# A change to a kernel

A Trainium2 kernel in raw Bass. Each change is traced through the code before it is run; then its result is given, and at the end why.

## The inputs

From the reference program:

~~~python
kernel_name = 'mk_early_fusion_embed_d4_tok_img768_r4_b00562'
~~~

The reference program's inputs, by name, type and shape:

~~~text
x: float32 [16, 3, 84, 84]
x_txt: int32 [16, 77]
L0_tok_conv_w: float32 [192, 3, 16, 16]
L0_tok_conv_b: float32 [192]
L0_tok_pos_table: float32 [1024, 192]
L0_txt_token_embeddings: float32 [50257, 192]
L0_attn_position_embeds: float32 [511, 192]
L0_attn_Wq: float32 [4, 48, 192]
L0_attn_Wk: float32 [4, 48, 192]
L0_attn_bk: float32 [768]
L0_attn_Wv: float32 [4, 48, 48]
L0_attn_bv: float32 [192]
L0_attn_r_kernel: float32 [192, 12, 64]
L0_attn_r_w_bias: float32 [12, 64]
L0_attn_r_r_bias: float32 [12, 64]
L0_attn_Wo: float32 [192, 192]
L0_attn_bo: float32 [192]
L0_attn_gamma: float32 [192]
L0_attn_beta: float32 [192]
L0_ffn_slots: float32 [64, 192]
L0_ffn_scale: float32 [64]
L0_ffn_fc1_weight: float32 [64, 192, 768]
L0_ffn_fc1_bias: float32 [64, 768]
L0_ffn_fc2_weight: float32 [64, 768, 192]
L0_ffn_fc2_bias: float32 [64, 192]
L0_ffn_norm_weight: float32 [192]
L1_attn_ln1_g: float32 [192]
L1_attn_ln1_b: float32 [192]
L1_attn_in_proj_w: float32 [192, 768]
L1_attn_conv_w: float32 [384, 4]
L1_attn_conv_b: float32 [384]
L1_attn_out_proj_w: float32 [384, 192]
L1_attn_ln2_g: float32 [192]
L1_attn_ln2_b: float32 [192]
L1_attn_qkv_w: float32 [192, 576]
L1_attn_qkv_b: float32 [576]
L1_attn_attn_proj_w: float32 [192, 192]
L1_attn_attn_proj_b: float32 [192]
L1_attn_ln3_g: float32 [192]
L1_attn_ln3_b: float32 [192]
L1_attn_ffn1_w: float32 [192, 768]
L1_attn_ffn1_b: float32 [768]
L1_attn_ffn2_w: float32 [768, 192]
L1_attn_ffn2_b: float32 [192]
L1_ffn_router_w: float32 [8, 192]
L1_ffn_w1: float32 [8, 512, 192]
L1_ffn_w2: float32 [8, 192, 512]
L2_attn_w_q: float32 [192, 768]
L2_attn_w_k: float32 [192, 768]
L2_attn_w_v: float32 [192, 768]
L2_attn_w_o: float32 [768, 192]
L2_attn_b_o: float32 [192]
L2_ffn_in_weight: float32 [768, 192]
L2_ffn_in_bias: float32 [768]
L2_ffn_out_weight: float32 [768, 192]
L3_attn_W_qkv: float32 [192, 576]
L3_attn_b_qkv: float32 [576]
L3_ffn_router_w: float32 [8, 192]
L3_ffn_w1: float32 [8, 192, 768]
L3_ffn_b1: float32 [8, 768]
L3_ffn_w2: float32 [8, 768, 192]
L3_ffn_b2: float32 [8, 192]
~~~

## The kernel

This version passes the check below. Parts that the changes do not touch are left out, as marked.

~~~python
from contextlib import ExitStack, contextmanager
import numpy as np
import concourse.bass as bass
from concourse import mybir
F32 = mybir.dt.float32
I32 = mybir.dt.int32
ACT = mybir.ActivationFunctionType
ALU = mybir.AluOpType
AX = mybir.AxisListType
NB = 16
T = 102
NPATCH = 25
# ... lines 13 to 16 left out
TG = GB * T
HEADS = 12
HPU = 3
UPB = HEADS // HPU
TU = HPU * T
FF = 768
FT = FF // 128
NSLOT = 64
NE = 8
# ... lines 26 to 29 left out
RING = 4
# ... lines 31 to 36 left out
TILE = 128
PICKS = 2 * NB
TILES = (2 * NB * T + NE * (TILE - 1)) // TILE
XRING, WRING, YRING, HRING = 4, 5, 4, 2
# ... lines 41 to 47 left out
SBANKS, TBANKS, OBANKS, XBANKS, FBANKS = (0, 1), (2, 3), (4, 5), (6, 7), (2, 3, 6, 7)
# ... lines 49 to 59 left out
    def one(self, name, by=1):
# ... lines 61 to 65 left out
    def bank(self, banks):
        n = self.turns_of_banks.get(banks, 0)
        self.turns_of_banks[banks] = n + 1
        return banks[n % len(banks)]
    def first_banks(self):
        self.turns_of_banks = {}
    def _settle(self, times):
        for name, n in self.turn.items():
            self.total[name] = self.total.get(name, 0) + n * times
        self.turn, self.per, self.turns_of_banks = {}, {}, {}
        self.i = None
    @contextmanager
    def loop(self, engine, times):
        self._settle(1)
        key = (self.who, self.loops)
        self.loops += 1
        self.per = dict(self.notes.get(key, {}))
        with engine.Fori(0, times) as i:
            self.i = i
            yield i
            self.notes[key] = dict(self.turn)
        self._settle(times)
def build(nc, t, out, scratch, flat, notes):
    rows_in = nc.dram_tensor("rows_in", (T * NB, 2 * TILE), F32, kind="Internal").ap()
    rows_out = nc.dram_tensor("rows_out", (2 * T * NB + TILES * TILE, D), F32, kind="Internal").ap()
    ctx = ExitStack()
    with ctx:
        def sb(name, shape, dt=F32):
            return ctx.enter_context(nc.sbuf_tensor(name, shape, dt))
        sem = {}
# ... lines 96 to 104 stand in the diff
        H = sb("H", [T, NB, D])
        XN = sb("XN", [T, GB, D])
        X1 = sb("X1", [T, GB, D])
        XT = sb("XT", [KD, 2, TG])
        QT = sb("QT", [128, 6, TG])
        PB = [sb(f"PB{j}", [T, 4, T]) for j in range(2)]
        PT = [sb(f"PT{j}", [T, 4, T]) for j in range(2)]
        ON = [sb(f"ON{j}", [T, FF]) for j in range(2)]
        OT = [sb(f"OT{j}", [128, 6, T]) for j in range(2)]
        YTB = SLOTS[0:KD + 1, 0:YTC].rearrange("p (k c) -> p k c", k=2)
        YT = YTB[0:KD, :, 0:NSLOT * NB].rearrange("p k (s b) -> p k s b", s=NSLOT)
        Y2T = SLOTS[0:KD, YTC:YTC + 2048].rearrange("p (k s b) -> p k s b", k=2, s=NSLOT)
        XA = SLOTS[0:T, 0:NB * D].rearrange("p (b d) -> p b d", b=NB)
        CT = SLOTS[0:NSLOT, YTC + 2048:YTC + 2048 + NB * T].rearrange("p (b t) -> p b t", b=NB)
        PB.append(ON[1][:, 0:4 * T].rearrange("p (h t) -> p h t", h=4))
        per_slot = lambda buf: buf[:].rearrange("p h t -> p (h t)")[:, 0:GB * NSLOT].rearrange(
            "p (b s) -> p b s", b=GB)
        LG4, CW, DW = per_slot(PT[0]), per_slot(PB[1]), per_slot(PT[1])
        DP = PB[0][0:NSLOT, :, :]
        Y2 = [ON[j][0:NSLOT, 0:D] for j in range(2)]
        flat_of = lambda buf, parts, c0, c1: buf[0:parts].rearrange("p k t -> p (k t)")[:, c0:c1]
        HR = flat_of(QT, 128, 0, FF)
        YR = flat_of(QT, 128, FF, FF + D)
        HS = HT[:, :, 0:128]
        quad1 = lambda buf: buf.rearrange("p (r k f) -> p r k f", r=RING, k=2)
        quad2 = lambda buf: buf.rearrange("p (r f d) -> p r f d", r=RING, f=FT)
# ... lines 131 to 138 stand in the diff
        YO = [flat_kt[:, past + j * D:past + (j + 1) * D] for j in range(YRING)]
        HG = [flat_ht[:, j * FF:(j + 1) * FF] for j in range(HRING)]
        ONEHOT = [buf[0:T, 0:NB * TILE].rearrange("p (b s) -> p b s", b=NB) for buf in (V, flat_ht)]
        WORTH = AREA[0:T, 0:PICKS * 2 * TILES].rearrange("p (j n) -> p j n", j=PICKS)
        REACHED = AREA[0:T, PICKS * 2 * TILES:PICKS * (3 * TILES + 1)].rearrange("p (j n) -> p j n", j=PICKS)
        HIGH = flat_kt[0:T, 0:PICKS * TILES].rearrange("p (j n) -> p j n", j=PICKS)
        XS = [V[:].rearrange("p (b d) -> p b d", b=NB), SLOTS[0:T, 0:NB * D].rearrange("p (b d) -> p b d", b=NB)]
        YB = [WM[0:T, c * NB * D:(c + 1) * NB * D].rearrange("p (b d) -> p b d", b=NB) for c in range(2)]
        def second_weights(n):
            return WM[:, 0:NE * n * D].rearrange("p (e w) -> p e w", e=NE)
        def first_weights(r, n):
            c = r * (FF + FF // 2)
            return SLOTS[:, c:c + n], SLOTS[:, c + n:c + n + n // 2]
        XND = [XN, ON[0][:, 0:GB * D].rearrange("p (b d) -> p b d", b=GB)]
        SL, SL2 = ON[0][0:NSLOT, D:2 * D], ON[1][0:NSLOT, D:2 * D]
        ident = sb("ident", [128, 128])
        ones = sb("ones", [128, 128])
        marked = sb("marked", [1, 8])
        amarked = sb("amarked", [1, 8])
        expo = sb("expo", [128, 2, GB])
        ST = sb("ST", [T, GB, 6])
        MV = sb("MV", [T, GB, 2])
        VE = sb("VE", [T, GB])
# ... lines 162 to 169 left out
        E1 = [QT[0:T, j, 0:NB * NE].rearrange("p (b e) -> p b e", b=NB) for j in range(6)]
# ... lines 171 to 174 left out
        spare = [QT[:, j, NB * NE:TG] for j in range(6)]
# ... lines 176 to 179 left out
        PAST = spare[1][0:T, 0:TILES * NE].rearrange("p (n e) -> p n e", e=NE)
        EXPERT = spare[2][0:T, 0:TILES]
        CHOICE, EMPTY = spare[3][:, 0:TILES], spare[3][:, TILES:2 * TILES]
        TOKEN, TARGET = sb("TOKEN", [128, TILES], I32), sb("TARGET", [128, TILES], I32)
        EXPERTS = sb("EXPERTS", [1, TILES], I32)
        GATE = sb("GATE", [128, TILES])
        NAMES = sb("NAMES", [T, PICKS])
        SPILL = sb("SPILL", [128, TILES])
# ... lines 188 to 206 left out
        QR = a0(128, 6, TG)
        PR = a0(T, HEADS, NREL)
        POS = [a0(T, HEADS, T) for _ in range(2)]
        patchT = HT[:, :, 0:NB * NPATCH].rearrange("p k (b n) -> p k b n", b=NB)
        convT = KT[:, :, 0:D]
# ... lines 212 to 217 left out
        STEPS34 = early[0:T, 2 * NSLOT + TILE:2 * NSLOT + TILE + TILES + 1]
# ... lines 219 to 228 left out
        wf1, bf1, wf2, bf2 = a1(KD, 2, FF), a1(128, FT), a1(128, FT, D), a1(T, D)
# ... lines 230 to 233 left out
        wo2, bo2 = a2(128, 6, D), a2(T, D)
        wi2, bi2, wu2 = a2(KD, 2, FF), a2(128, FT), a2(128, FT, D)
        wqkv3, bqk3, bv3 = a2(KD, 2, 3 * D), a2(KD, 4), a2(T, D)
        decay = a2(T, T)
        rt3, bb1, bb2 = a2(KD, 2, NE), a2(128, NE, FT), a2(NE, D)
        psum = [ctx.enter_context(nc.psum_tensor(f"bank{k}", [128, 512], F32)) for k in range(8)]
        for k in range(8):
            signal(f"bank_full{k}", f"bank_free{k}")
        for r in range(WRING):
            signal(f"expert_in{r}", f"expert_used{r}")
        for r in range(XRING):
            signal(f"gathered{r}")
        for r in range(YRING):
            signal(f"scattered{r}")
        signal("patches_loaded", "ids_loaded", "words_loaded", "w0_loaded", "w1_loaded", "w2_loaded",
               "slots_loaded",
               "constants_ready", "area_cleared", "w0_cleared", "padded",
               "vector_step", "pool_step",
               "vector_passed", "tensor_passed",
               "power_in", "power_out",
               "xn_ready", "xn_taken",
               "xt_ready",
               "xt_copied",
               "scores_ready",
               "probs_in", "probs_ready",
               "sums_ready",
               "exp_ready",
               "pr_ready", "pr_stored", "pos_loaded0", "pos_loaded1", "pos_used",
               "conv_ready", "gate_ready", "gated",
               "slot_in", "yt_ready", "yt_padded",
               "fc1_loaded0", "fc1_loaded1", "fc2_loaded0", "fc2_loaded1",
# ... lines 265 to 271 stand in the diff
        def head(buf, h, per_tile, dk, cols):
            unit, j = h // HPU, h % HPU
            p = (unit % per_tile) * (128 // per_tile)
            return buf[p:p + dk, (unit // per_tile) * HPU + j, cols]
        def cols(bb):
            return slice(bb * T, (bb + 1) * T)
        UNITS = GB * UPB
        STEPS = UNITS + 5
        AVBANK, PROJBANK = OBANKS
        def av_place(dv, h):
            if dv == 16:
                return 32 * (h % 4), 32, h // 4, 0
            return 64 * (h % 2), 64, h // 2 % 3, h // 6
        def av_filled(dv, unit):
            return unit % (UPB if dv == 16 else UPB // 2) == (UPB if dv == 16 else UPB // 2) - 1
        def by_head(dv):
            width = 32 if dv == 16 else dv
            return V[:, 0:GB * HEADS * width].rearrange("p (h d) -> p h d", d=width)
        def last_of(step):
            return step // UPB if 0 <= step < UNITS and step % UPB == UPB - 1 else None
        @block.sync
        def _(sp):
            at = Count("sp", notes)
            def load(dst, src, name):
# ... lines 296 to 303 left out
            for g in range(4):
                rows = slice((g % 2) * 48, (g % 2) * 48 + 48)
                for w, name in ((wq0, "Wq"), (wk0, "Wk")):
                    tiles = w[rows, g // 2, :].rearrange("p (j two d) -> p j two d", j=HPU, two=2)
                    load(tiles[:, :, g % 2, :], t[name][g].rearrange("i (j d) -> i j d", j=HPU), "w0_loaded")
# ... lines 309 to 317 left out
            def fill_quad(q):
                half, four = q % 2, slice(RING * q, RING * q + RING)
                if q >= 2:
                    sp.wait_ge(sem[f"fc1_used{half}"], q // 2)
                sp.dma_start(S1[half][0:KD], t["fc1"][four, 0:KD].rearrange("s p k f -> p s k f")
                             ).then_inc(sem[f"fc1_loaded{half}"], 16)
                sp.dma_start(S1[half][KD:KD + 1, :, 0, :], t["fc1"][four, KD:KD + 1, 0].rearrange("s p f -> p s f")
                             ).then_inc(sem[f"fc1_loaded{half}"], 16)
                if q >= 2:
                    sp.wait_ge(sem[f"fc2_used{half}"], q // 2)
                sp.dma_start(S2[half], t["fc2"][four].rearrange("s p f d -> p s f d")
                             ).then_inc(sem[f"fc2_loaded{half}"], 16)
# ... lines 330 to 376 left out
            def load_experts(w1, n):
                sp.wait_ge(sem["experts_known"], at.take("experts_known"))
                for i in range(TILES):
# ... lines 380 to 389 left out
                for r in range(WRING):
                    if r != (TILES - 1) % WRING:
                        at.one(f"expert_used{r}")
            def load_outputs():
                for r in range(YRING):
                    sp.wait_ge(sem[f"scattered{r}"], at.take(f"scattered{r}", 16 * len(range(r, TILES, YRING))))
                for c in range(2):
                    half = rows_out[c * T * NB:(c + 1) * T * NB].rearrange("(t b) d -> t b d", b=NB)
                    for p0, p1 in ROW_PARTS:
                        sp.dma_start(YB[c][p0:p1], half[p0:p1]).then_inc(sem["y_loaded"], 16)
            sp.wait_ge(sem["attn1_done"], 1)
            load_area(((wq2, "q2", KD), (wk2, "k2", KD), (wv2, "v2", KD), (wo2, "o2", 128),
# ... lines 402 to 407 left out
            sp.wait_ge(sem["moe_done"], 1)
            sp.dma_start(second_weights(FT), t["m3w2"].rearrange("e p f d -> p e (f d)")
# ... lines 410 to 420 left out
        def _(pool):
# ... lines 422 to 447 left out
            pool.iota(SPILL[:], pattern=[[TILE, TILES]], base=2 * NB * T + 1, channel_multiplier=1,
                      allow_small_or_imprecise_dtypes=True)
            pool.memset(CUM[:], 0.0).then_inc(sem["constants_ready"], 1)
            def power(half, rows=T, width=GB):
                pool.wait_ge(sem["power_in"], at.take("power_in"))
                pool.tensor_tensor(RS[0:rows, 0:width], VE[0:rows, 0:width], expo[0:rows, half, 0:width],
                                   ALU.pow).then_inc(sem["power_out"], at.one("power_out"))
# ... lines 455 to 458 left out
            def probabilities():
                for n in range(UNITS):
                    pool.wait_ge(sem["sums_ready"], at.take("sums_ready"))
                    p = PB[n % 3][:, 0:HPU, :]
                    scale = RCU[:, n % 3, 0:HPU].unsqueeze(2).to_broadcast([T, HPU, T])
# ... lines 464 to 483 left out
            step(pool.iota(STEPS34, pattern=[[1, TILES + 1]], base=0, channel_multiplier=0,
# ... lines 485 to 494 left out
            for k in range(2):
                for q in range(2):
                    dst = wqk1[:, k, q * 384:(q + 1) * 384].rearrange("p (j u d) -> p u j d", j=HPU, d=32)
                    src = wqkv1[:, k, q * D:(q + 1) * D].rearrange("p (u j d) -> p u j d", j=HPU, d=16)
                    last = pool.tensor_copy(dst[:, :, :, 0:16], src)
            last.then_inc(sem["padded"], 1)
            def gate(place):
                for c in range(CT3):
                    pool.wait_ge(sem["gate_ready"], at.take("gate_ready"))
                    pool.tensor_tensor(QT[:, CT3 * place + c, :], HT[:, c, :], HT[:, 3 + c, :], ALU.mult
# ... lines 505 to 519 left out
                probabilities()
            def expert_rows(loads):
                pool.wait_ge(sem["places_ready"], at.take("places_ready"))
                pool.tensor_tensor(WORTH[:, :, TILES:2 * TILES], HIGH, GATES.unsqueeze(2).to_broadcast([T, PICKS, TILES]),
                                   ALU.mult).then_inc(sem["gates_ready"], 1)
                def gather(i):
                    pool.indirect_dma_start(XG[i % XRING], None, rows_in,
                                            bass.IndirectOffsetOnAxis(ap=TOKEN[:, i:i + 1], axis=0),
                                            bounds_check=NB * T - 1, oob_is_err=False
                                            ).then_inc(sem[f"gathered{i % XRING}"], 16)
                pool.wait_ge(sem["rows_stored"], loads * STORED)
                pool.wait_ge(sem["tokens_known"], at.take("tokens_known"))
                for i in range(XRING):
                    gather(i)
                pool.wait_ge(sem["targets_known"], at.take("targets_known"))
                for i in range(TILES):
                    pool.wait_ge(sem["y_ready"], at.take("y_ready"))
                    pool.indirect_dma_start(rows_out, bass.IndirectOffsetOnAxis(ap=TARGET[:, i:i + 1], axis=0),
                                            YO[i % YRING], None,
                                            bounds_check=2 * NB * T + TILES * TILE - 1, oob_is_err=False
                                            ).then_inc(sem[f"scattered{i % YRING}"], 16)
                    if i + XRING < TILES:
                        gather(i + XRING)
            attention_inputs()
# ... lines 544 to 549 stand in the diff
                powers(1)
            expert_rows(2)
        @block.vector
        def _(dve):
            at = Count("dve", notes)
            at.one("yt_ready")
            tt, ts, stt = dve.tensor_tensor, dve.tensor_scalar, dve.scalar_tensor_tensor
            def step(ins):
                ins.then_inc(sem["vector_step"], at.one("vector_step"))
                dve.wait_ge(sem["vector_step"], at.now("vector_step"))
            def give(ins, name):
                ins.then_inc(sem[name], at.one(name))
            def full(k):
                dve.wait_ge(sem[f"bank_full{k}"], at.take(f"bank_full{k}"))
                return psum[k]
            def mark(name):
                n = at.bank(MARKS)
                give(dve.memset(marked[:, n:n + 1], 0.0), name)
            def free(ins, k):
                ins.then_inc(sem[f"bank_free{k}"], at.one(f"bank_free{k}"))
                dve.wait_ge(sem[f"bank_free{k}"], at.now(f"bank_free{k}"))
            def power(ins):
                give(ins, "power_in")
                dve.wait_ge(sem["power_out"], at.take("power_out"))
# ... lines 574 to 598 left out
            def group(buf, g):
                return buf[:, bass.ds(g * GB, GB), :]
# ... lines 601 to 613 left out
            def maxima(n, pos, scale):
                k = at.bank(SBANKS)
                dve.wait_ge(sem["scores_ready"], at.take("scores_ready"))
                scores = psum[k][0:T, 0:TU].rearrange("p (h t) -> p h t", h=HPU)
                bb, unit = n // UPB, n % UPB
                if pos:
                    if unit == 0:
                        dve.wait_ge(sem[f"pos_loaded{bb % 2}"], at.take(f"pos_loaded{bb % 2}", 16))
                    p = PB[n % 3][:, 0:HPU, :]
                    ins = tt(p, scores, POS[bb % 2][:, HPU * unit:HPU * unit + HPU, :], ALU.add)
                    if unit == UPB - 1:
# ... lines 625 to 629 left out
                step(dve.tensor_reduce(MX[:, 0:HPU], scores, AX.X, ALU.max))
                give(ts(NMU[:, n % 3, 0:HPU], MX[:, 0:HPU], -scale, None, ALU.mult), "probs_in")
                dve.wait_ge(sem["probs_in"], at.now("probs_in"))
            def inverse_sums(n):
                dve.wait_ge(sem["exp_ready"], at.take("exp_ready"))
                give(dve.reciprocal(RCU[:, n % 3, 0:HPU], SMU[:, n % 3, 0:HPU]), "sums_ready")
                dve.wait_ge(sem["sums_ready"], at.now("sums_ready"))
            def attention(dv, pos, scale, finish):
                for s in range(STEPS):
                    n = s - 4
                    if 0 <= n < UNITS and av_filled(dv, n % UPB):
                        tile = 3 * av_place(dv, HPU * (n % UPB))[3]
                        src = full(AVBANK)[:, 0:3 * T].rearrange("p (k t) -> p k t", k=3)
                        free(dve.tensor_copy(OT[n // UPB % 2][:, tile:tile + 3, :], src), AVBANK)
                    if last_of(s - 5) is not None:
                        finish(last_of(s - 5), full(PROJBANK)[0:T, 0:D], PROJBANK)
                    if s < UNITS:
                        maxima(s, pos, scale)
                    if 0 <= s - 1 < UNITS:
                        inverse_sums(s - 1)
            def values(v, dv, bias):
                per = 2 * D // dv
                v5 = by_head(dv)
                for first in range(0, GB * HEADS, per):
                    k = at.bank(OBANKS)
                    src = full(k)[0:T, 0:per * dv].rearrange("p (h d) -> p h d", d=dv)
                    if bias is None:
                        last = dve.tensor_copy(v5[:, first:first + per, 0:dv], src)
                    else:
                        for j in range(per // HEADS):
                            last = tt(v5[:, first + j * HEADS:first + (j + 1) * HEADS, 0:dv],
                                      src[:, j * HEADS:(j + 1) * HEADS, :],
                                      bias.rearrange("p (h d) -> p h d", d=dv), ALU.add)
# ... lines 663 to 719 left out
            def attend_0(g):
                values(V, 16, bv0)
                attention(16, True, 0.125, lambda bb, o, k: free(tt(a_of(g)(bb), o, a_of(g)(bb), ALU.add), k))
# ... lines 723 to 731 left out
            def dispatch(par):
# ... lines 733 to 741 left out
                o = psum[k][0:NSLOT, 0:TG].rearrange("p (b t) -> p b t", b=GB)
# ... lines 743 to 759 left out
            def hidden_columns():
                for half in range(2):
                    k = at.bank(SBANKS)
                    src = full(k)[:, 0:3 * 128].rearrange("p (f c) -> p f c", f=3)
                    free(dve.tensor_copy(HS[:, 3 * half:3 * half + 3, :], src), k)
# ... lines 765 to 794 left out
            def convolve(g):
                for c in range(CT3):
                    dve.wait_ge(sem["gated"], at.take("gated"))
                    k = at.bank(SBANKS)
                    src = full(k)[:, 0:TG].rearrange("p (b t) -> p b t", b=GB)
                    y = HT[:, c, :].rearrange("p (b t) -> p b t", b=GB)
# ... lines 801 to 812 left out
            def attend_1(g):
                values(V, 16, bv1)
                attention(16, False, 0.25, lambda bb, o, k: free(tt(a_of(g)(bb), a_of(g)(bb), o, ALU.add), k))
# ... lines 816 to 874 left out
            def places(layer):
# ... lines 876 to 888 left out
                step(tt(PAST, wide(STEPS34[:, 0:TILES], NE), FULL8.unsqueeze(1).to_broadcast([T, TILES, NE]),
# ... lines 890 to 898 left out
                steps = STEPS34.unsqueeze(1).to_broadcast([T, PICKS, TILES + 1])
                step(tt(REACHED, wide(PLACE, TILES + 1), steps, ALU.is_ge))
                give(tt(HIGH, REACHED[:, :, 0:TILES], REACHED[:, :, 1:TILES + 1],
                        ALU.subtract), "places_ready")
                dve.wait_ge(sem["places_ready"], at.now("places_ready"))
                step(tt(WORTH[:, :, 0:TILES], HIGH, wide(NAMES[:], TILES), ALU.mult))
# ... lines 905 to 907 left out
                for c in range(2):
                    for half in range(2):
                        b = slice(half * (NB // 2), (half + 1) * (NB // 2))
# ... lines 911 to 914 left out
                named = o[:, 0:TILES]
# ... lines 916 to 920 left out
                free(dve.tensor_copy(GATE[:], o[:, TILES:2 * TILES]), k)
            def experts():
# ... lines 923 to 925 left out
                def outputs(i):
                    k = at.bank(OBANKS)
                    src = full(k)[:, 0:D]
                    if i >= YRING:
                        dve.wait_ge(sem[f"scattered{i % YRING}"], at.take(f"scattered{i % YRING}", 16))
                    give(ts(YO[i % YRING], src, GATE[:, i:i + 1], None, ALU.mult), "y_ready")
                    mark(f"bank_free{k}")
                for i in range(TILES + 2):
                    if i < TILES:
# ... lines 935 to 937 left out
                for r in range(YRING):
                    at.one(f"scattered{r}", 16)
# ... lines 940 to 961 left out
            dve.wait_ge(sem["y_loaded"], 4 * 16)
# ... lines 963 to 967 left out
            def attend_2(g):
                values(V, 64, None)
                attention(64, False, 0.125, lambda bb, o, k: free(tt(h_of(g)(bb), h_of(g)(bb), o, ALU.add), k))
            def mlp_2(g):
                pairs(lambda bb, o: tt(h_of(g)(bb), h_of(g)(bb), o, ALU.add))
            def attend_3(g):
# ... lines 974 to 981 left out
                o = full(k)[0:T, 0:TG].rearrange("p (b t) -> p b t", b=GB)
# ... lines 983 to 987 left out
            mark("moe_done")
# ... lines 989 to 1001 left out
            dve.wait_ge(sem["y_loaded"], 2 * 4 * 16)
# ... lines 1003 to 1006 left out
        def _(act):
# ... lines 1008 to 1011 left out
            def full(k):
                act.wait_ge(sem[f"bank_full{k}"], at.take(f"bank_full{k}"))
                return psum[k]
            def free(ins, k):
                give(ins, f"bank_free{k}")
            def mark(name):
                n = at.bank(MARKS)
                give(activation(amarked[:, n:n + 1], ident[0:1, 0:1], ACT.Copy), name)
            def turned(dst, scale=None, bias=None):
                for part in range(2):
                    k = at.bank(XBANKS)
                    src = full(k)[0:KD, 0:TG]
                    if scale is None:
                        free(activation(dst[:, part, :], src, ACT.Copy), k)
# ... lines 1026 to 1028 left out
            def hidden(tiles, func, bias, src_ready=None):
                for m in range(tiles):
                    k = at.bank(FBANKS)
                    src = full(k)[:, 0:TG]
                    free(activation(HT[:, m, :], src, func, bias=0.0 if bias is None else bias(m)), k)
            def expert_hidden(n, func, bias=None):
                if bias is not None:
                    act.wait_ge(sem["experts_known"], at.now("experts_known") + 2)
                for i in range(TILES):
# ... lines 1038 to 1051 left out
            def exponentials(buf, scale=1.0, name="probs_ready"):
                act.wait_ge(sem["probs_in"], at.take("probs_in"))
                give(activation(buf, buf, ACT.Exp, scale=scale), name)
            def attention(scale, pos=None):
                for s in range(STEPS):
                    if s < UNITS:
                        k = at.bank(SBANKS)
                        act.wait_ge(sem["probs_in"], at.take("probs_in"))
                        for j in range(HPU):
                            p = PB[s % 3][:, j, :]
                            last = activation(p, p if pos else psum[k][0:T, cols(j)], ACT.Exp, scale=scale,
                                              bias=NMU[:, s % 3, j:j + 1], accum_out=SMU[:, s % 3, j:j + 1])
                        give(last, "exp_ready")
                    if 0 <= s - 2 < UNITS:
                        k = at.bank(TBANKS)
                        src = full(k)[0:T, 0:TU].rearrange("p (h t) -> p h t", h=HPU)
                        free(activation(PT[s % 2][:, 0:HPU, :], src, ACT.Copy), k)
                    if pos and s in (UPB, 2 * UPB):
                        pos()
            for k in TBANKS + XBANKS:
# ... lines 1072 to 1074 left out
            k = at.bank(XBANKS)
            src = full(k)[0:KD, 0:2 * NSLOT].rearrange("p (k s) -> p k s", k=2)
            free(activation(slT[:], src, ACT.Copy), k)
            act.wait_ge(sem["w0_loaded"], W0_LOADS)
            for p in range(6):
                k = at.bank(TBANKS)
                free(activation(RT[:, p, :], full(k)[:, 0:NREL], ACT.Copy), k)
            with at.loop(act, NG) as g:
                turned(XT)
                for p in range(6):
                    k = at.bank(XBANKS)
                    src = full(k)[:, 0:TG]
                    activation(QT[:, p, :], src, ACT.Identity, bias=rw0[:, p:p + 1])
                    free(activation(QR[:, p, :], src, ACT.Identity, bias=rr0[:, p:p + 1]), k)
                def pos_rows():
                    act.wait_ge(sem["pr_stored"], at.now("pr_ready") * 16 + 16)
                    for h0, h1 in POS_PAIRS:
                        k = at.bank(XBANKS)
                        src = full(k)[0:T, 0:2 * NREL].rearrange("p (h n) -> p h n", h=2)
                        free(activation(PR[:, h0:h1 + 1:h1 - h0, 0:NREL], src, ACT.Copy), k)
                    mark("pr_ready")
                pos_rows()
                for p in range(6):
                    k = at.bank(XBANKS)
                    free(activation(KT[:, p, :], full(k)[:, 0:TG], ACT.Identity, bias=bk0[:, p:p + 1]), k)
                pos_rows()
                attention(0.125, pos_rows)
            with at.loop(act, NG // 2) as i:
                for g in (2 * i, 2 * i + 1):
# ... lines 1104 to 1107 left out
                    src = full(k)[0:NSLOT, 0:TG].rearrange("p (b t) -> p b t", b=GB)
                    free(activation(CT[:, bass.ds(g * GB, GB), :], src, ACT.Copy), k)
                    k = at.bank(TBANKS)
                    src = full(k)[0:T, 0:GB * NSLOT].rearrange("p (b s) -> p b s", b=GB)
                    free(activation(DW, src, ACT.Copy), k)
                    k = at.bank(XBANKS)
                    src = full(k)[0:KD, :].rearrange("p (k b s) -> p k s b", k=2, b=GB)
                    activation(YT[:, 0, :, bass.ds(g * GB, GB)], src[:, 0], ACT.Copy)
                    free(activation(YT[:, 1, :, bass.ds(g * GB, GB)], src[:, 1], ACT.Copy), k)
# ... lines 1117 to 1121 left out
            for b in range(NB):
                k = at.bank(XBANKS)
                free(activation(Y2[b % 2], full(k)[0:NSLOT, 0:D], ACT.Copy), k)
            act.wait_ge(sem["w1_loaded"], 16 * W1_LOADS)
            act.wait_ge(sem["padded"], 1)
            with at.loop(act, NG) as g:
                turned(XT, g1[:, 0, :], b1[:, 0, :])
                for c in range(CT3):
                    act.wait_ge(sem["gated"], at.take("gated"))
                    k = at.bank(TBANKS)
                    free(activation(HT[:, 3 + c, :], full(k)[:, 0:TG], ACT.Silu), k)
                    act.wait_ge(sem["conv_ready"], at.take("conv_ready"))
                    give(activation(HT[:, c, :], HT[:, c, :], ACT.Silu), "gate_ready")
            with at.loop(act, NG) as g:
                turned(XT, g1[:, 1, :], b1[:, 1, :])
                for dst in range(6):
                    k = at.bank(XBANKS)
                    free(activation((QT, KT)[dst // 3][:, dst % 3, :], full(k)[:, 0:TG], ACT.Identity,
                                    bias=bqk1[:, dst:dst + 1]), k)
                attention(0.25)
            with at.loop(act, NG) as g:
                turned(XT, g1[:, 2, :], b1[:, 2, :])
                hidden(FT, ACT.Gelu, lambda m: bf1[:, m:m + 1])
            def router_inputs():
                for g in range(NG):
                    turned(XT)
            act.wait_ge(sem["attn1_done"], 1)
            router_inputs()
            exponentials(E1[0], name="exp_ready")
            expert_hidden(I1, ACT.Silu)
# ... lines 1152 to 1161 stand in the diff
                hidden(FT, ACT.Gelu, lambda m: bi2[:, m:m + 1])
            with at.loop(act, NG) as g:
                turned(XT)
                for dst in range(4):
                    k = at.bank(XBANKS)
                    free(activation((QT, KT)[dst // 2][0:KD, dst % 2, :], full(k)[0:KD, 0:TG], ACT.Identity,
                                    bias=bqk3[:, dst:dst + 1]), k)
            router_inputs()
            exponentials(E1[0], name="exp_ready")
            for first in range(0, NB, 4):
                k = at.bank(TBANKS)
                src = full(k)[0:NE, 0:TG].rearrange("p (b t) -> p b t", b=4)
                free(activation(WT8[:, first:first + 4, :], src, ACT.Copy), k)
            expert_hidden(FF, ACT.Gelu, lambda e, m: bb1[:, bass.ds(e, 1), m])
        @block.tensor
        def _(pe):
            at = Count("pe", notes)
            def claim(banks, k=None):
                k = at.bank(banks) if k is None else k
                pe.wait_ge(sem[f"bank_free{k}"], at.now(f"bank_full{k}") + 1)
                return k, psum[k]
            def filled(ins, k):
                ins.then_inc(sem[f"bank_full{k}"], at.one(f"bank_full{k}"))
# ... lines 1185 to 1199 left out
            def turn_group(src, part_of):
                out = []
                for part in range(2):
                    k, p = claim(XBANKS)
                    for bb in range(GB):
                        last = pe.transpose(p[0:KD, cols(bb)], part_of(src, bb, part), ident[0:T, 0:T])
# ... lines 1206 to 1216 left out
                return [(w[:, part, n0:n1], x[:, part, :]) for part in range(2)]
            def token_rows(x, bb, w, n0=0, n1=D):
                return [(x[:, part, cols(bb)], w[:, part, n0:n1]) for part in range(w.shape[1])]
            def pairs(pieces):
                out = []
                for first in range(0, GB, 2):
                    k, p = claim(OBANKS)
                    for bb in (first, first + 1):
                        last = product(p[0:T, (bb - first) * D:(bb - first + 1) * D], pieces(bb))
                    out.append(filled(last, k))
                return out
            def mlp(tiles, w1, x, w2):
                tokens = []
                for m in range(tiles):
                    k, p = claim(FBANKS)
                    last = product(p[:, 0:TG], [(w1[:, part, m * 128:(m + 1) * 128], x(part)) for part in range(2)])
                    tokens.append(filled(last, k))
                for first in range(0, GB, 2):
                    k, p = claim(OBANKS)
                    for bb in (first, first + 1):
                        for m in range(tiles):
                            if bb == 0:
                                moved(tokens[m])
# ... lines 1240 to 1246 stand in the diff
                        bb, unit = s // UPB, s % UPB
                        k = at.bank(SBANKS)
                        if s < 2:
                            pe.wait_ge(sem[f"bank_free{k}"], at.now(f"bank_full{k}") + 1)
                        else:
# ... lines 1252 to 1259 stand in the diff
                        bb, unit = n // UPB, n % UPB
                        if n == 0:
                            moved(*v_moved)
                        moved(pt_moved[n])
                        if unit == 0 or av_filled(dv, unit - 1):
                            claim(None, AVBANK)
                        for j in range(HPU):
                            h = HPU * unit + j
                            row, rows, tile, _ = av_place(dv, h)
                            last = pe.matmul(psum[AVBANK][row:row + rows, cols(tile)],
                                             by_head(dv)[:, bb * HEADS + h, :], PT[n % 2][:, j, :],
                                             start=True, stop=True)
                        if av_filled(dv, unit):
                            o_moved[bb] = filled(last, AVBANK)
                    n = s - 2
                    if 0 <= n < UNITS:
                        pe.wait_ge(sem["probs_ready"], at.take("probs_ready"))
                        k, p = claim(TBANKS)
                        for j in range(HPU):
                            last = pe.transpose(p[0:T, cols(j)], PB[n % 3][:, j, :], ident[0:T, 0:T])
                        pt_moved[n] = filled(last, k)
                    if pos and s in (UPB, 2 * UPB):
                        pos(2 if s == UPB else 3)
                    bb = last_of(s - 4)
                    if bb is not None:
                        moved(o_moved[bb])
                        k, p = claim(None, PROJBANK)
                        filled(product(p[0:T, 0:D], [(OT[bb % 2][:, n, :], wo[:, n, :])
                                                     for n in range(3 if dv == 16 else 6)]), k)
# ... lines 1289 to 1299 left out
            k, p = claim(XBANKS)
# ... lines 1301 to 1312 left out
            with at.loop(pe, NG) as g:
                xt()
                v_moved = []
                for first in range(0, GB, 2):
                    k, p = claim(OBANKS)
                    for bb in (first, first + 1):
                        for part in range(2):
                            c = (bb - first) * D + part * KD
                            last = pe.matmul(p[0:T, c:c + KD], XT[:, part, cols(bb)], wv0[:, part, :],
                                             start=True, stop=True)
                            say_taken(last)
                    v_moved.append(filled(last, k))
                def project(w):
                    out = []
                    for p6 in range(6):
                        k, p = claim(XBANKS)
                        part, c = p6 // 3, (p6 % 3) * 128
                        out.append(filled(pe.matmul(p[:, 0:TG], w[:, part, c:c + 128], XT[:, part, :],
                                                    start=True, stop=True), k))
                    return out
                def pos(bb):
                    for pair in POS_PAIRS:
                        k, p = claim(XBANKS)
                        for j, h in enumerate(pair):
                            last = pe.matmul(p[0:T, j * NREL:(j + 1) * NREL], head(QR, h, 2, 64, cols(bb)),
                                             head(RT, h, 2, 64, slice(0, NREL)), start=True, stop=True)
                        filled(last, k)
                moved(*project(wq0)[-2:])
                pos(0)
                k_moved = project(wk0)
                pos(1)
                moved(*k_moved[-2:])
                attention(64, 2, 16, wo0, v_moved, pos)
            with at.loop(pe, NG // 2):
                for x in XND:
# ... lines 1348 to 1357 left out
                    for bb in range(GB):
                        last = pe.transpose(psum[k][0:NSLOT, cols(bb)], LG4[:, bb, :], ident[0:T, 0:T])
# ... lines 1360 to 1363 left out
                    for bb in range(GB):
                        last = pe.transpose(p[0:NSLOT, cols(bb)], CW[:, bb, :], ident[0:T, 0:T])
# ... lines 1366 to 1372 left out
                    k, p = claim(XBANKS)
# ... lines 1374 to 1388 left out
            def into_slots(q):
                half = q % 2
                pe.wait_ge(sem[f"fc1_loaded{half}"], 32 * (q // 2 + 1))
                rows = (KD + 1, KD)
                for c0, c1 in ((0, 512), (512, FF)):
                    k, p = claim(TBANKS)
                    filled(slots_product(p[:, 0:c1 - c0], 2, lambda r, m: (
                        YTB[0:rows[m], m, NB * (RING * q + r):NB * (RING * q + r) + 32],
                        S1[half][0:rows[m], r, m, c0:c1])), k)
            def out_of_slots(q):
                half = q % 2
                pe.wait_ge(sem[f"fc2_loaded{half}"], 16 * (q // 2 + 1))
# ... lines 1401 to 1403 left out
                slot_out[q] = filled(slots_product(p[:, 0:D], FT, lambda r, f: (
                    HS[:, f, 32 * r:32 * r + 32], S2[half][:, r, f, :]), used), k)
# ... lines 1406 to 1441 left out
            for s in range(NB + 1):
                if s < NB:
                    k, p = claim(XBANKS)
# ... lines 1445 to 1448 left out
                if s >= 1:
                    b = s - 1
                    moved(y2[b])
                    if b % 2 == 0:
                        k, p = claim(OBANKS)
                        kk = k
                    last = pe.matmul(psum[kk][0:T, (b % 2) * D:(b % 2 + 1) * D], CT[:, b, :], Y2[b % 2],
                                     start=True, stop=True)
                    if b % 2:
                        filled(last, kk)
            pe.wait_ge(sem["w1_loaded"], 16 * W1_LOADS)
            pe.wait_ge(sem["padded"], 1)
            def convolution_in():
                at.first_banks()
                xt()
                for c in range(CT3):
                    k, p = claim(SBANKS)
                    filled(product(p[:, 0:TG], two(win1, c * 128, (c + 1) * 128)), k)
                    k, p = claim(TBANKS)
                    filled(product(p[:, 0:TG], two(win1, INNER + c * 128, INNER + (c + 1) * 128)), k)
            def convolution_out(place):
                pe.wait_ge(sem["gated"], at.take("gated", CT3) + CT3)
                pairs(lambda bb: token_rows(QT[:, CT3 * place:CT3 * place + CT3, :], bb, wout1))
# ... lines 1472 to 1479 left out
            with at.loop(pe, NG) as g:
                xt()
                qk = []
                for dst in range(6):
                    k, p = claim(XBANKS)
                    qk.append(filled(product(p[:, 0:TG], two(wqk1, dst * 128, (dst + 1) * 128)), k))
                v_moved = pairs(lambda bb: token_rows(XT, bb, wqkv1, 2 * D, 3 * D))
                moved(*qk[-2:])
                attention(16, 4, 16, wp1, v_moved)
            with at.loop(pe, NG) as g:
                xt()
                mlp(FT, wf1, lambda part: XT[:, part, :], wf2)
# ... lines 1492 to 1508 left out
            def tables():
                k, p = claim(OBANKS)
                pe.wait_ge(sem["gates_ready"], at.take("gates_ready"))
                for j in range(PICKS):
                    if j % (NB // 2) == 0:
                        pe.wait_ge(sem["onehot_ready"], at.take("onehot_ready"))
                    last = pe.matmul(p[:, 0:2 * TILES], ONEHOT[j // NB][:, j % NB, :], WORTH[:, j, :],
                                     start=j == 0, stop=j == PICKS - 1)
                filled(last, k)
            def experts(n, layer):
# ... lines 1519 to 1547 left out
                def second(i):
                    e = pe.value_load(EXPERTS[0:1, i:i + 1], min_val=0, max_val=NE - 1)
                    moved(*hidden[i])
                    k, p = claim(OBANKS)
                    for f in range(2 * per):
                        last = pe.matmul(p[:, 0:D], HG[i % HRING][:, f * 128:(f + 1) * 128],
                                         w2[:, bass.ds(e, 1), f * D:(f + 1) * D].rearrange("p o d -> p (o d)"),
                                         start=f == 0, stop=f == 2 * per - 1)
                    filled(last, k)
                turn(0)
                for i in range(TILES + 1):
                    if i < TILES:
                        first(i)
                    if i + 1 < TILES:
                        turn(i + 1)
                    if i >= 1:
                        second(i - 1)
            router_inputs(rt1, 0)
            at.one("exp_ready")
            pe.wait_ge(sem["router_ready"], at.take("router_ready"))
            k, p = claim(OBANKS)
            filled(pe.matmul(p[0:T, 0:NB * NE], ones[0:T, 0:T], E1[0].rearrange("p b e -> p (b e)"),
                             start=True, stop=True), k)
            ranks()
# ... lines 1572 to 1577 stand in the diff
                for w in (wq2, wk2):
                    for p6 in range(6):
                        k, p = claim(XBANKS)
                        qk.append(filled(product(p[:, 0:TG], two(w, p6 * 128, (p6 + 1) * 128)), k))
                v_moved = []
                for bb in range(GB):
                    for c in range(0, FF, 2 * D):
# ... lines 1585 to 1591 stand in the diff
            with at.loop(pe, NG) as g:
                xt()
                qk = []
                for dst in range(4):
                    k, p = claim(XBANKS)
                    qk.append(filled(product(p[0:KD, 0:TG], two(wqkv3, dst * KD, (dst + 1) * KD)), k))
                v_moved = pairs(lambda bb: token_rows(XT, bb, wqkv3, 2 * D, 3 * D))
                moved(*qk[-2:])
                k, p = claim(SBANKS)
                for bb in range(GB):
                    last = product(p[0:T, cols(bb)], [(KT[0:KD, part, cols(bb)], QT[0:KD, part, cols(bb)])
                                                      for part in range(2)])
                moved(*v_moved, filled(last, k))
                pairs(lambda bb: [(PT[0][:, bb, :], V[:, bb * D:(bb + 1) * D])])
            router_inputs(rt3, 1)
            ranks()
            pe.wait_ge(sem["router_ready"], at.take("router_ready"))
            w_moved = []
            for first in range(0, NB, 4):
                k, p = claim(TBANKS)
                for j in range(4):
                    last = pe.transpose(p[0:NE, cols(j)], E1[1][:, first + j, :], ident[0:T, 0:T])
                w_moved.append(filled(last, k))
            moved(*w_moved[-2:])
# ... lines 1616 to 1622 left out
def laid_out(i):
# ... lines 1624 to 1637 left out
    tiled = lambda v: v.reshape(-1, 2, 2, HPU, 64).transpose(0, 1, 3, 2, 4).reshape(v.shape)
# ... lines 1639 to 1641 left out
    t = {
# ... lines 1643 to 1664 left out
        "qk1_b": qkv_b[:2 * D].reshape(2, UPB, HPU, 16).transpose(0, 1, 3, 2),
# ... lines 1666 to 1675 left out
        "m3b1": a["L3_ffn_b1"].reshape(NE, FT, 128).transpose(2, 0, 1), "m3b2": a["L3_ffn_b2"],
# ... lines 1677 to 1697 left out
~~~

## The check

Each version is built for the chip and then run in the instruction-level simulator with its race detector on. The run must end, and the outputs must be finite and agree with the reference within bounds. A version can fail by a data race, a semaphore race, a deadlock, NaN or inf, wrong values, a read of memory that it has not written, or a refusal by the build. The simulator fills memory that was never written with NaN and refuses most reads of bytes that still belong to an earlier tile.

## Change 1, to the kernel above

~~~diff
--- before.py
+++ after.py
@@ -96,9 +96,9 @@
         def signal(*names):
             for name in names:
                 sem[name] = ctx.enter_context(nc.semaphore(name))
-        KT = sb("KT", [128, 6, TG])
+        KZ = sb("KZ", [128, 2, 6, TG])
+        KT, HT = KZ[:, 0, :, :], KZ[:, 1, :, :]
         V = sb("V", [T, GB * HEADS * 64])
-        HT = sb("HT", [128, FT, TG])
         WM = sb("WM", [128, RING * (2 * FF + FT * D)])
         SLOTS = sb("SLOTS", [128, YTC + 2 * NSLOT * NB + NB * T])
         AREA = sb("AREA", [128, 13620])
@@ -131,8 +131,8 @@
         mid, end = RING * 2 * FF, RING * (2 * FF + FT * D)
         S1 = [quad1(WM[0:KD + 1, 0:mid]), quad1(AREA[0:KD + 1, 0:mid])]
         S2 = [quad2(WM[:, mid:end]), quad2(AREA[:, mid:end])]
-        flat_kt = KT[:].rearrange("p k t -> p (k t)")
-        flat_ht = HT[:].rearrange("p k t -> p (k t)")
+        flat_kt = KT.rearrange("p k t -> p (k t)")
+        flat_ht = HT.rearrange("p k t -> p (k t)")
         XG, XTG = ([flat_kt[:, 2 * TILE * j:2 * TILE * (j + 1)] for j in js]
                    for js in (range(XRING), range(XRING, XRING + 2)))
         past = 2 * TILE * (XRING + 2)
@@ -265,7 +265,7 @@
                "fc1_used0", "fc1_used1", "fc2_used0", "fc2_used1",
                "rows_ready", "rows_stored", "mask_ready", "experts_known", "places_ready", "gates_ready",
                "onehot_ready", "tokens_known", "targets_known", "tables_ready", "second_loaded",
-               "y_ready", "y_loaded", "moe_done",
+               "y_ready", "y_loaded", "moe_done", "halves_cleared",
                "attn0_done", "attn1_done",
                "router_ready", "out_ready", "out_stored")
         block = ctx.enter_context(nc.Block())
@@ -544,6 +544,11 @@
             with at.loop(pool, 2 * NG - 1):
                 powers(1)
             expert_rows(1)
+            for r in range(YRING):
+                pool.wait_ge(sem[f"scattered{r}"], 16 * len(range(r, TILES, YRING)))
+            for half in range(2):
+                pool.memset(KZ[64 - 64 * half:128 - 64 * half, half, :, :], 0.0).then_inc(sem["halves_cleared"], 1)
+            pool.wait_ge(sem["halves_cleared"], 2)
             powers(1)
             attention_inputs()
             with at.loop(pool, 3 * NG - 1):
@@ -1152,10 +1157,14 @@
             act.wait_ge(sem["w2_loaded"], 16 * W2_LOADS)
             with at.loop(act, NG) as g:
                 turned(XT)
-                for buf in (QT, KT):
-                    for p in range(6):
-                        k = at.bank(XBANKS)
-                        free(activation(buf[:, p, :], full(k)[:, 0:TG], ACT.Copy), k)
+                for p in range(6):
+                    k = at.bank(XBANKS)
+                    free(activation(QT[:, p, :], full(k)[:, 0:TG], ACT.Copy), k)
+                for p in range(6):
+                    k = at.bank(XBANKS)
+                    src = full(k)[:, 0:TG]
+                    activation(KZ[0:64, 0, p, :], src[0:64], ACT.Copy)
+                    free(activation(KZ[64:128, 1, p, :], src[64:128], ACT.Copy), k)
                 attention(0.125)
             with at.loop(act, NG) as g:
                 turned(XT)
@@ -1240,7 +1249,7 @@
                             last = pe.matmul(p[0:T, (bb - first) * D:(bb - first + 1) * D], HT[:, m, cols(bb)],
                                              w2[:, m, 0:D], start=m == 0, stop=m == tiles - 1)
                     filled(last, k)
-            def attention(dk, per_tile, dv, wo, v_moved, pos=None):
+            def attention(dk, per_tile, dv, wo, v_moved, pos=None, whole=False):
                 pt_moved, o_moved = {}, {}
                 for s in range(STEPS):
                     if s < UNITS:
@@ -1252,8 +1261,11 @@
                             pe.wait_ge(sem["exp_ready"], at.take("exp_ready"))
                         for j in range(HPU):
                             h = HPU * unit + j
-                            last = pe.matmul(psum[k][0:T, cols(j)], head(QT, h, per_tile, dk, cols(bb)),
-                                             head(KT, h, per_tile, dk, cols(bb)), start=True, stop=True)
+                            q, kk = head(QT, h, per_tile, dk, cols(bb)), head(KT, h, per_tile, dk, cols(bb))
+                            if whole:
+                                tile = unit // 2 * HPU + j
+                                q, kk = QT[:, tile, cols(bb)], KZ[:, unit % 2, tile, cols(bb)]
+                            last = pe.matmul(psum[k][0:T, cols(j)], q, kk, start=True, stop=True)
                         last.then_inc(sem["scores_ready"], at.one("scores_ready"))
                     n = s - 3
                     if 0 <= n < UNITS:
@@ -1572,6 +1584,7 @@
             tables()
             experts(I1, 0)
             pe.wait_ge(sem["w2_loaded"], 16 * W2_LOADS)
+            pe.wait_ge(sem["halves_cleared"], 2)
             with at.loop(pe, NG) as g:
                 xt()
                 qk = []
@@ -1585,7 +1598,7 @@
                         k, p = claim(OBANKS)
                         v_moved.append(filled(product(p[0:T, 0:2 * D], token_rows(XT, bb, wv2, c, c + 2 * D)), k))
                 moved(*qk[-2:])
-                attention(64, 2, 64, wo2, v_moved[-2:])
+                attention(64, 2, 64, wo2, v_moved[-2:], whole=True)
             with at.loop(pe, NG) as g:
                 xt()
                 mlp(FT, wi2, lambda part: XT[:, part, :], wu2)
~~~

### Trace

1. The hunks, in order.
- Hunk 1: `KT` and `HT` become halves 0 and 1 of one tensor `KZ` [128, 2, 6, TG].
- Hunk 2: `flat_kt` and `flat_ht` are rearranged from these views.
- Hunk 3: new semaphore `halves_cleared`.
- Hunk 4: after `expert_rows(1)`, GpSimd waits on `scattered0..3`, memsets `KZ[64:128, 0]` and `KZ[0:64, 1]` to zero with +1 each, and waits for 2.
- Hunk 5: ScalarE's layer-2 K copy is split. PSUM rows 0:64 go to `KZ[0:64, 0, p]` and rows 64:128 to `KZ[64:128, 1, p]`, with `free` on the second.
- Hunks 6, 7: `attention` gains `whole`, with scores from 128-row operands.
- Hunk 8: TensorE waits `halves_cleared >= 2` before the layer-2 loop.
- Hunk 9: that loop passes `whole=True`.

2. Shapes. `FT = 768 // 128 = 6`, so `KZ` holds what `KT` and `HT` held and SBUF does not grow. `UPB = 4`. `p[0:NE, 0:TG]` is split with `b=4`, so `TG = 408` and `GB = 4`. A half is 6 × 408 = 2448 contiguous floats per partition, so `(k t)` still merges. `HT[:, :, 0:128]`, `patchT` and `convT` slice a view and name the same bytes as before. Lines 13 to 16 are left out.

3. Does `whole` select the same head? With `per_tile = 2`, `head` gives partition `(unit % 2) * 64` and tile `(unit // 2) * 3 + j`. The new tile is `unit // 2 * HPU + j`, the same.
- Unit 0: tiles 0..2, `KZ[:, 0]`, K in rows 0:64, zeros in 64:128.
- Unit 1: tiles 0..2, `KZ[:, 1]`, zeros in rows 0:64, K in 64:128.
- Unit 3: tiles 3..5, half 1.

The full `QT` tile times the half-zero K leaves only the wanted head's 64 products. The other `QT` rows are finite, since ScalarE writes all 128 rows of tiles 0..5 in this loop. Operands are [128, 102] fp32 starting at partition 0, and the output `psum[k][0:T, cols(j)]` with `start=True, stop=True` is unchanged.

4. The waits on `scattered{r}`. `TILES = (3264 + 8 × 127) // 128 = 4280 // 128 = 33`. Ring 0 gets tiles 0, 4, ..., 32, which is 9 DMAs and 144. Rings 1 to 3 get 8 DMAs and 128. These are the first expert layer's totals, starting from zero, and they equal the amounts in `load_outputs`, which already waits for them from the sync queue. No further scatter can be issued before the wait, because `expert_rows(2)` comes later on the same GpSimd queue. The Trainium skill, "DMA: Bandwidth & Descriptors", states that the full increment means the data has landed. The thresholds are reachable and exact.

5. What did the cleared bytes last hold? `flat_kt` carries `XG` (columns 0:1024), `XTG` (1024:1536), `YO` (from 1536) and `HIGH`. `flat_ht` carries `HG` and `ONEHOT[1]`. Each earlier access is tested against the memsets.
- `YO` reads by the scatters are covered by step 4 directly, and VectorE's `YO` writes precede each scatter through `y_ready`.
- `HG` reads in `second(i)`: the last matmul carries `filled`, VectorE's `outputs(i)` waits `full(k)` and gives `y_ready`, and GpSimd waits on it for all 33 tiles. The Trainium skill, "TensorE: Matmul & The Clock Gate", states that matmuls complete in program order. `second(32)` is the last call in `experts`, so the reads in `turn`, `first` and `tables` are complete too.
- ScalarE's `HG` writes precede `second(i)` through `moved(*hidden[i])`.
- Gathers 0..32 into `XG` are all issued before the memsets. Their consumer `turn` is left out, along with the writer of `XTG`.
- `HIGH` is read by GpSimd for `WORTH`, which gives `gates_ready`. `tables` waits on that, so it lies on the same chain.

The printed chain orders every visible earlier access before the zeros.

6. The memsets themselves. Half 0: `KZ[64:128, 0]`. Half 1: `KZ[0:64, 1]`. Both are SBUF, start on quadrant boundaries and are disjoint. Both carry a completion increment, so only the value 2 is waited on, and it is met only when both finish. The semaphore is used once, outside any loop.

7. Can the new waits close a cycle? TensorE waits `halves_cleared` after `experts(I1, 0)` has been issued in full. GpSimd needs only the scatters, which need `y_ready`, which needs TensorE work ahead of that wait. The following `powers(1)` serves VectorE, which first waits `y_loaded`, itself behind the same scatters. TensorE's `xt()` comes after the clear, and the clear does not depend on it. No cycle forms.

8. Who writes `KZ` between the clear and the first score? ScalarE's two copies write the complementary halves, so they do not overlap the zeros. They wait `full(k)` on banks filled after `pe.wait_ge(sem["halves_cleared"], 2)`. Their write-after-read against expert reads is ordered by that same wait. `KZ[64:128, 1]` is the one region not written here before: its earlier readers were `HG` matmuls, complete per step 5. VectorE lines 940 to 961 and 963 to 967 are left out.

9. Are the copies complete before the scores? The bank count on ScalarE is still 12 draws of `XBANKS`, alternating 6, 7, and each gets one `free`. `moved(*qk[-2:])` waits for the frees of K tiles 4 and 5. Each `free` sits on the second copy, and the first copy precedes it on the ScalarE queue, which the Trainium skill, "PSUM — Partial Sum Buffer", calls strict FIFO. So the bank is released after both reads, and the last free covers both writes. The second copy reads PSUM partitions 64:128 and writes SBUF partitions 64:128, equal starts, fp32.

10. Do the zeros survive all `NG` trips (16 / 4 = 4)? Inside the loop, `PB`, `PT`, `OT`, `V`, `QT` and `XT` are among the buffers written, and `PB[2]` is in `ON[1]`. None aliases `KZ`. On trip g+1 ScalarE rewrites the K halves after `full(k)` of matmuls that follow trip g's scores, so both halves are released in matmul order.

11. After the loop. `hidden` overwrites all of `HT` in the next loop, behind `full(k)` of `mlp` matmuls later than the last score. Layer 3 writes `KT[0:KD, 0:2]` before reading it. The second expert layer rewrites `XG`, `YO`, `HG` and `HIGH`. `rows_in` is read with `oob_is_err=False`, so skipped rows may keep old bytes, which are finite values either way.

12. Weighing. No printed line shows a race, an unmet wait, an unwritten read or a wrong head. The riskiest new access is the memset over `XG`, `XTG`, `YO` and `HG` just after the expert layer. It is closed by the `scattered{r}` waits at 144, 128, 128, 128, and toward its readers by `pe.wait_ge(sem["halves_cleared"], 2)`. The version should pass.

Verdict before the run: it passes the check (chance of passing: 82 in 100).

### Result

The version passed the check. It also gave the right result on a Trainium2 chip.

## Why change 1 passed

A near version failed with a data race:

~~~text
RaceCondition: Serialization hazard (Pool instruction with Q7 core 0 writing SBUF partitions 64-79 then Pool instruction with Q7 core 4 writing SBUF partitions 64-79): the earlier instruction is Pool instruction #300 and engine Pool is only synchronized with Pool instructions through #233 when the current instruction issues; two Q7 cores both reading, or both writing, the same 16 SBUF partitions at the same time can corrupt data and hang the Pool engine (seen on trn2 hardware). Make the Pool engine wait for the earlier instruction's completion before it issues the current one.
Earlier instruction:
[cut]
~~~

From that version to this one:

~~~diff
--- before.py
+++ after.py
@@ -549,4 +549,5 @@
             for half in range(2):
                 pool.memset(KZ[64 - 64 * half:128 - 64 * half, half, :, :], 0.0).then_inc(sem["halves_cleared"], 1)
+            pool.wait_ge(sem["halves_cleared"], 2)
             powers(1)
             attention_inputs()
~~~

The tightest place is on GpSimd, after the second memset. Q7 cores are counted from the operand's start partition. The half 0 memset writes `KZ[64:128, 0]`, so core 0 writes partitions 64-79. An instruction that starts at partition 0 writes 64-79 through core 4. The message names this pair of cores. The earlier instruction, #300, matches that memset, the one printed Pool write that starts at partition 64, and the wait on its completion removes the report; the later one is likely the `ALU.pow` write to `RS` in `powers(1)`, whose 102 rows include 64-79, with core 4 on 64-79 if `RS` starts at partition 0 (its allocation is not printed). The second memset covers 0:64 and cannot be it.

The rule comes from the message: two Q7 cores writing the same 16 partitions at once can corrupt data and hang Pool. It names partitions, not bytes. The Trainium skill, "GPSIMD Engine Reference", states that consecutive Pool instructions are no barrier between cores. The `power_in` wait in `power` follows VectorE, which has not waited for anything behind these memsets, so without the added line Pool was synchronized with itself only through #233. `pool.wait_ge(sem["halves_cleared"], 2)` holds Pool until both memsets complete.

The other risks close as traced: `scattered{r}` at 144, 128, 128, 128 before the clear, TensorE's wait after it. The near version on a chip: not run.

The trace in hindsight. The forecast was right, but the trace missed the deciding line. Step 1 lists GpSimd's own wait for 2; no step says what it protects, and step 6 compares the memsets only with each other, not with `powers(1)`. Steps 3 to 5 and 8 carried the pass. Step 8 holds for ScalarE's two copies in "`KZ[64:128, 1]` is the one region not written here before", since the old copy wrote all 128 rows of `KT`. It is incomplete: the memset newly writes `KZ[0:64, 1]`, and the earlier readers include the `ONEHOT[1]` matmuls in `tables`, not only the `HG` matmuls. Step 12 names the waits before the clear and toward TensorE, and leaves out Pool's own wait. Steps 2, 5 and 8 rested on left-out lines (`turn`, `XTG`, VectorE's block); the pass settles that no race was reported there.

To carry over. When a Pool compute instruction is added whose operand starts at a partition other than 0, count the Q7 cores from that start and compare with the Pool instructions before and after it: where different cores both write, or both read, the same 16 partitions, Pool itself needs a wait from which the earlier completion follows, or an explicit drain, even for different tensors.
